# A change to a kernel

A Trainium2 kernel in raw Bass. Each change is traced through the code before it is run; then its result is given, and at the end why.

## The inputs

From the reference program:

~~~python
kernel_name = 'mk_xattn_ffn_d2_seqx_r8_a98c64'
~~~

The reference program's inputs, by name, type and shape:

~~~text
x: float32 [4, 256, 256]
ctx_1024: float32 [4, 256, 128]
L0_xattn_in_proj_w: float32 [256, 128]
L0_xattn_conv_w: float32 [256, 4]
L0_xattn_conv_b: float32 [256]
L0_xattn_x_proj_w: float32 [40, 256]
L0_xattn_dt_proj_w: float32 [256, 8]
L0_xattn_dt_proj_b: float32 [256]
L0_xattn_A_log: float32 [256, 16]
L0_xattn_D: float32 [256]
L0_ffn_norm1_w: float32 [256]
L0_ffn_norm2_w: float32 [256]
L0_ffn_wq: float32 [256, 2048]
L0_ffn_wk: float32 [256, 512]
L0_ffn_wv: float32 [256, 512]
L0_ffn_wo: float32 [2048, 256]
L0_ffn_gate_w: float32 [256, 8]
L0_ffn_w1: float32 [8, 256, 512]
L0_ffn_w3: float32 [8, 256, 512]
L0_ffn_w2: float32 [8, 512, 256]
L1_xattn_Wq: float32 [128, 128]
L1_xattn_bq: float32 [128]
L1_xattn_Wk: float32 [128, 128]
L1_xattn_bk: float32 [128]
L1_ffn_gate_w: float32 [1024, 256]
L1_ffn_gate_b: float32 [1024]
L1_ffn_val_w: float32 [1024, 256]
L1_ffn_val_b: float32 [1024]
L1_ffn_out_w: float32 [256, 1024]
L1_ffn_out_b: float32 [256]
~~~

## The kernel

This version passes the check below. Parts that the changes do not touch are left out, as marked.

~~~python
import math
from contextlib import ExitStack
import numpy as np
import concourse.bass as bass
from concourse import mybir
F32 = mybir.dt.float32
F32R = mybir.dt.float32r
BF16 = mybir.dt.bfloat16
U32 = mybir.dt.uint32
ALU = mybir.AluOpType
ACT = mybir.ActivationFunctionType
AX = mybir.AxisListType.X
P = 128
B, S, D, C = 4, 256, 256, 128
T = B * S
NT = T // P
KD = D // P
DI, NS, DC, DR = 256, 16, 4, 8
EH = DI // P
H, KV, HD = 16, 4, 128
NP = H // 2
E, F = 8, 512
FT = F // P
HID = 4 * D
HT = HID // P
EPS = 1e-5
# ... lines 27 to 29 left out
WE = KD * F * 2 + FT * D
COLS = dict(conv_w=(0, EH * DC), conv_b=(8, EH), dt_b=(10, EH), D=(12, EH), A_log=(14, EH * NS),
            norm1=(46, KD), norm2=(48, KD), bq=(50, 1), bk=(51, 1))
NCOLS = 60
def counts(*names):
    return {name: n + 1 for n, name in enumerate(names)}
FILLS = 13
# ... lines 37 to 39 left out
PE_M = counts(*[("x", h, c) for h, c in HC], *[("qk1", j, c) for j, c in HC], ("absw",), ("bc", 0), ("bc", 1), ("dt", 0), ("dt", 1),
              *[("energy", b) for b in range(B)], *[("delta", h, c) for h, c in HC],
              *[("p1T", b) for b in range(B)], *[("yT", b) for b in range(B)])
ACT_M = counts(("sqrt",), *[("x", h, c) for h, c in HC], *[("qk1", j, c) for j, c in HC],
               *[("absw", i) for i in range(3)], ("u", 0), ("u", 1), ("z",), ("dt", 0), ("dt", 1), ("A",), ("A_neg",),
               *[("p1", t) for t in range(NT)], ("abs", 0), ("abs", 1), ("exp", 0), ("exp", 1), ("ln", 0), ("ln", 1),
               *[("p1T", b) for b in range(B)])
DVE_M = counts(("stats",), ("aggr",), ("var",), ("rstd",), ("ln_z",), *[("tap", h, k) for h in range(EH) for k in range(DC)],
               ("diag", 0), ("diag", 1), ("gam",), ("gam_r",),
               ("part1",), ("rest1",), ("part2",), ("rest2",), ("part3",),
# ... lines 50 to 55 stand in the diff
    ctx = ExitStack()
    with ctx:
        def sb(name, shape, dt=F32, stack=ctx):
            return stack.enter_context(nc.sbuf_tensor(name, shape, dt))
        def sem(name):
            return ctx.enter_context(nc.semaphore(name))
        x_tok = sb("x_tok", [P, NT, D])
        x_hat = sb("x_hat", [P, NT, D])
        ident_s = sb("ident_s", [P, P])
        ident_b = sb("ident_b", [P, P], BF16)
        mask_s = sb("mask_s", [P, P], BF16)
        ones = sb("ones", [P, P])
        col = sb("col", [P, NCOLS])
# ... lines 69 to 71 left out
        bias_o = sb("bias_o", [P, D])
        stats = sb("stats", [P, NT, 6])
        mv = sb("mv", [P, NT, 2])
        sd = sb("sd", [P, NT])
        rstd = sb("rstd", [P, NT])
        rr = sb("rr", [P, NT])
        var = sb("var", [P, NT])
# ... lines 79 to 84 stand in the diff
        wv_s = sb("wv_s", [P, KD, KV * HD], stack=late)
        cos_s = sb("cos_s", [P, S], stack=late)
        sin_s = sb("sin_s", [P, S], stack=late)
        l1_raw = sb("l1_raw", [P, 3, KD * HID], stack=late)
# ... lines 89 to 110 left out
        weighed = sb("weighed", [P, EH, T], stack=mam)
# ... lines 112 to 125 left out
        oT = sb("oT", [P, NP, 2, S], stack=late)
# ... lines 127 to 130 left out
        l1_t = sb("l1_t", [P, 2, 512], stack=late)
        late.close()
        moe = ExitStack()
# ... lines 134 to 142 stand in the diff
        top_f = sb("top_f", [P, NT, 8], stack=moe)
# ... lines 144 to 157 stand in the diff
        xq = sb("xq", [P, 2, D], BF16, stack=fin)
        xqT = sb("xqT", [P, 2, KD, P], BF16, stack=fin)
        x_n = sb("x_n", [P, 2, D], stack=fin)
# ... lines 161 to 172 left out
        def c_of(name, i=0):
            a = COLS[name][0] + i
            return col[:, a:a + 1]
        ld_x, ld_ctx, ld_small, ld_att, ld_l1, ld_wo, ld_gw = (
            sem(n) for n in ("ld_x", "ld_ctx", "ld_small", "ld_att", "ld_l1", "ld_wo", "ld_gw"))
        ld_w = [sem("ld_w0"), sem("ld_w1")]
        stored = sem("stored")
        pe_m, act_m, dve_m, pool_m = (sem(n) for n in ("pe_m", "act_m", "dve_m", "pool_m"))
        pe_b, pe_c, act_b, act_c, act_decay, dve_drive, dve_state, pool_w, pe_y = (
            sem(n) for n in ("pe_b", "pe_c", "act_b", "act_c", "act_decay", "dve_drive", "dve_state", "pool_w", "pe_y"))
        ln_dve, ln_act = sem("ln_dve"), sem("ln_act")
        a_xn, a_fill, a_free, a_xfree, a_rope, a_s, a_rmax, a_max, a_exp, a_inv, a_norm, a_pT_ps, a_pT, a_o_ps, a_o, a_wo, a_h = (
            sem(n) for n in ("a_xn", "a_fill", "a_free", "a_xfree", "a_rope", "a_s", "a_rmax", "a_max", "a_exp", "a_inv",
                             "a_norm", "a_pT_ps", "a_pT", "a_o_ps", "a_o", "a_wo", "a_h"))
        q_t1, q_t2, q_w = sem("q_t1"), sem("q_t2"), sem("q_w")
# ... lines 188 to 193 stand in the diff
                             "f_silu", "f_biased", "f_hid"))
        f_hmax, f_hscale, f_hround, f_hq, f_hT, f_hTs, f_y, f_sum, f_done = (
            sem(n) for n in ("f_hmax", "f_hscale", "f_hround", "f_hq", "f_hT", "f_hTs", "f_y", "f_sum", "f_done"))
        block = ctx.enter_context(nc.Block())
        def bank(n, a=0, b=512):
            return ps[:, n, a:b]
# ... lines 200 to 202 left out
        def _(sp):
            sp.dma_start(x_tok[:], x).then_inc(ld_x, 16)
            for dst, src in ((ctx_s, ctxT), (w_in_s, w_inT), (col, cols)):
                sp.dma_start(dst[:], src).then_inc(ld_ctx, 16)
# ... lines 207 to 212 stand in the diff
                sp.dma_start(dst[:], src).then_inc(ld_att, 16)
            for dst, src in ((bias_s[:, 0, :], gate1_b), (bias_s[:, 1, :], val1_b), (bias_o[:], out1_b)):
# ... lines 215 to 228 stand in the diff
            sp.wait_ge(stored, 16)
        @block.gpsimd
        def _(pool):
            pool.memset(pre[:, :, :, 0:DC - 1], 0.0).then_inc(pool_m, 1)
            pool.memset(decay[:], 0.0).then_inc(pool_m, 1)
            pool.memset(ones[:], 1.0).then_inc(pool_m, 1)
            def weigh(n, k, first):
# ... lines 236 to 247 left out
            def divide(b, p):
                pool.wait_ge(a_inv, b * NP + (p + 1))
# ... lines 250 to 254 left out
            def batch(b, more):
                for p in range(NP):
                    if p + 1 < NP:
                        divide(b, p + 1)
                if more:
                    divide(b + 1, 0)
            divide(0, 0)
# ... lines 262 to 276 stand in the diff
                pool.wait_ge(f_biased, n + 1)
                pool.wait_ge(f_silu, n + 1)
                pool.tensor_tensor(hid_f[:, k, :], gate_f[:, k, :], val_f[:, k, :], ALU.mult).then_inc(f_hid, 1)
            with pool.Fori(0, NT // 2) as j:
# ... lines 281 to 283 left out
        def _(act):
            act.wait_ge(dve_m, DVE_M[("var",)])
            act.activation(sd[:], var[:], ACT.Sqrt).then_inc(act_m, 1)
            act.wait_ge(ld_ctx, 48)
            for h, c in HC:
                act.wait_ge(pe_m, PE_M[("x", h, c)])
                act.activation(pre[:, h, 2 * c:2 * c + 2, DC - 1:], bank(2 * h + c).rearrange("p (b s) -> p b s", s=S),
                               ACT.Copy).then_inc(act_m, 1)
            for j, c in HC:
                act.wait_ge(pe_m, PE_M[("qk1", j, c)])
                act.activation(weighed[:, j, 512 * c:512 * c + 512], bank(4 + 2 * j + c), ACT.Identity,
                               bias=c_of("bq", j)).then_inc(act_m, 1)
            act.wait_ge(ld_l1, 48)
            for i in range(3):
                if i:
                    act.wait_ge(act_m, ACT_M[("absw", i - 1)])
                act.activation(b_row[:].rearrange("p a t -> p (a t)"), l1_raw[:, i, :], ACT.Abs,
                               accum_out=gam_p[:, i:i + 1]).then_inc(act_m, 1)
            for h in range(EH):
                act.wait_ge(dve_m, DVE_M[("tap", h, DC - 1)])
                act.activation(u[:, h, :], drive[:, h, :], ACT.Silu, bias=c_of("conv_b", h)).then_inc(act_m, 1)
            act.wait_ge(dve_m, DVE_M[("ln_z",)])
            act.activation(z[:], z[:], ACT.Silu).then_inc(act_m, 1)
            for c in range(2):
                act.wait_ge(pe_m, PE_M[("dt", c)])
                act.activation(dt_lo[:, 512 * c:512 * c + 512], ps[0:DR, 2 + c, :], ACT.Copy).then_inc(act_m, 1)
            a0 = COLS["A_log"][0]
            act.activation(A_neg[:], col[:, a0:a0 + EH * NS], ACT.Exp).then_inc(act_m, 1)
            act.wait_ge(act_m, ACT_M[("A",)])
            act.activation(A_neg[:], A_neg[:], ACT.Copy, scale=-1.0).then_inc(act_m, 1)
            act.wait_ge(dve_m, DVE_M[("neg1",)])
            for t in range(NT):
                act.wait_ge(pe_m, PE_M[("energy", t // 2)])
                act.activation(du[:].rearrange("p a t -> p (a t)")[:, t * S:(t + 1) * S], bank(4 + t // 2, t % 2 * S, t % 2 * S + S),
                               ACT.Exp, bias=neg1[:, t:t + 1], accum_out=sum1[:, t:t + 1]).then_inc(act_m, 1)
# ... lines 319 to 328 left out
            for b in range(B):
                act.wait_ge(pe_m, PE_M[("p1T", b)])
                act.activation(att1[:, :, b, :], bank(4 + b).rearrange("p (h m) -> p h m", h=2), ACT.Copy).then_inc(act_m, 1)
            def scan(n, k, first):
# ... lines 333 to 335 left out
                act.activation(b_row[:, k, :], ps[:, 0:2, :].rearrange("p c t -> p (c t)"), ACT.Copy).then_inc(act_b, 1)
# ... lines 337 to 353 left out
            for i in range(2):
                act.wait_ge(ln_dve, [3, 7][i])
                act.activation(sd[:], var[:], ACT.Sqrt).then_inc(ln_act, 1)
            def transposed(b):
                act.wait_ge(a_fill, b * FILLS + 1)
# ... lines 359 to 361 left out
            def values(b):
                for t in range(2):
                    act.wait_ge(a_fill, b * FILLS + (6 + t))
                    act.activation(v_s[:, t, :], bank(t), ACT.Copy).then_inc(a_xfree, 1)
            def exps(b, p):
                act.wait_ge(a_max, b * NP + (p + 1))
                for q, (lo, hi) in enumerate(((0, P), (P, 3 * P))):
                    for m in range(2):
                        i = 2 * q + m
# ... lines 371 to 376 stand in the diff
                    act.activation(probsT[:, p % 2, :], ps[:, 5:7, :].rearrange("p c t -> p (c t)")[:, 0:768], ACT.Copy)\
                        .then_inc(a_pT, 1)
                    act.wait_ge(a_o_ps, b * NP + (p + 1))
                    act.activation(oT[:, p, :, :].rearrange("p a s -> p (a s)"), bank(7), ACT.Copy).then_inc(a_o, 1)
                    if p + 2 < NP:
# ... lines 382 to 387 stand in the diff
                    exps(b + 1, 1)
            transposed(0)
            values(0)
            exps(0, 0)
            exps(0, 1)
# ... lines 393 to 416 stand in the diff
                act.wait_ge(t_pe, i + 1)
                act.activation(x3T[:, i // 2, i % 2 * 512:i % 2 * 512 + 512], bank(i), ACT.Copy).then_inc(t_act, 1)
            act.wait_ge(t_dve, 13)
            act.activation(sd[:], var[:], ACT.Sqrt).then_inc(t_act, 1)
            def turned_x(n, k):
                act.wait_ge(f_xT, n + 1)
                act.activation(xqT[:, k, :, :], ps_b(4)[:, 0:D].rearrange("p (a t) -> p a t", a=KD), ACT.Copy).then_inc(f_xTs, 1)
            def front(n, k, ahead):
# ... lines 425 to 428 left out
                act.activation(gate_f[:, k, :], gate_f[:, k, :], ACT.Silu).then_inc(f_silu, 1)
                if ahead:
                    turned_x(n + 2, k)
            def back(n, k):
                act.wait_ge(f_hscale, n + 1)
                act.activation(hid_r[:, k, :], hid_f[:, k, :], ACT.Identity, scale=g_h[:, k, 2:3], bias=round_s[:]).then_inc(f_hround, 1)
                act.wait_ge(f_hT, n + 1)
                act.activation(hqT[:, k, :, :], ps_b(5).rearrange("p (a t) -> p a t", a=HT), ACT.Copy).then_inc(f_hTs, 1)
# ... lines 437 to 451 left out
        def _(pe):
            def mm(dst, lhsT, rhs, start=True, stop=True):
                return pe.matmul(dst, lhsT, rhs, start=start, stop=stop, skip_group_check=True)
            def mm3(dst, left, right, start, stop):
                (a_hi, a_lo), (b_hi, b_lo) = left, right
                mm(dst, a_lo, b_hi, start, False)
                mm(dst, a_hi, b_lo, False, False)
                return mm(dst, a_hi, b_hi, False, stop)
# ... lines 460 to 536 left out
            def heads(b, i):
# ... lines 538 to 548 left out
                last.then_inc(a_fill, 1)
            def values(b, t):
# ... lines 551 to 553 left out
                last.then_inc(a_fill, 1)
            def scores(b, p):
                pe.wait_ge(a_rope, b * 10 + (p + 5))
                pe.wait_ge(a_exp, b * NP + (p + 1))
# ... lines 558 to 566 left out
                last.then_inc(a_s, 1)
            def turn_probabilities(b, p):
                pe.wait_ge(a_norm, b * NP + (p + 3))
                pe.wait_ge(a_pT, b * NP + (p + 1))
                if p == 0:
                    pe.wait_ge(a_h, b + 1)
# ... lines 573 to 577 left out
            def sums_of_values(b, p):
                pe.wait_ge(a_pT, b * NP + (p + 2))
                pe.wait_ge(a_o, b * NP + (p + 1))
                kv = p // 2
                mm(bank(7), v_s[:, 0, kv * HD:(kv + 1) * HD], probsT[:, p % 2, 0:512], True, False)
                mm(bank(7).rearrange("p (m q) -> p m q", m=2)[:, :, P:S], v_s[:, 1, kv * HD:(kv + 1) * HD],
                   probsT[:, p % 2, 512:768].rearrange("p (m q) -> p m q", m=2), False, True).then_inc(a_o_ps, 1)
            def project_out(t):
# ... lines 586 to 591 stand in the diff
                        heads(b, 5 + p)
                    turn_probabilities(b, p)
                    if p + 2 < NP:
                        scores(b, p + 2)
                    if p > 5 and more:
                        heads(b + 1, p - 6)
                    sums_of_values(b, p)
                    if p == 5 and more:
                        transposed(b + 1)
                if more:
                    heads(b + 1, 2)
# ... lines 603 to 608 stand in the diff
                    heads(b + 1, 4)
                    scores(b + 1, 0)
                    scores(b + 1, 1)
# ... lines 612 to 618 left out
            scores(0, 0)
            scores(0, 1)
            pe.wait_ge(ld_wo, 16)
# ... lines 622 to 663 stand in the diff
                    tile = i % 2 * 4 + t
                    last = pe.transpose(bank(i, t * P, t * P + P), x_hat[:, tile, i // 2 * P:i // 2 * P + P], ident_s[:])
                last.then_inc(t_pe, 1)
            for b in range(B):
                pe.wait_ge(t_act, 4 + b // 2)
                for t in range(2):
                    for nh in range(2):
                        a = b * S + t * P
# ... lines 672 to 720 left out
        def _(dve):
# ... lines 722 to 754 left out
                dve.tensor_scalar(diag_D[:, h, :], ident_s[:], c_of("D", h), None, ALU.mult).then_inc(dve_m, 1)
# ... lines 756 to 850 left out
            def normed(b, first):
                if not first:
                    dve.wait_ge(a_fill, b * FILLS + (1 - FILLS))
                for t in range(2):
                    dve.tensor_scalar(xn[:, t, :], x_hat[:, bass.ds(b * 2 + t, 1), :].rearrange("p a d -> p (a d)"),
                                      rr[:, bass.ds(b * 2 + t, 1)], None, ALU.mult).then_inc(a_xn, 1)
            def rope(b, i):
                dve.wait_ge(a_fill, b * FILLS + (ROPE_FILL[i] + 1))
# ... lines 859 to 871 left out
            def maxima(b, p):
                dve.wait_ge(a_s, b * NP + (p + 1))
# ... lines 874 to 876 left out
                dve.wait_ge(a_rmax, b * NP + (p + 1))
                dve.tensor_scalar(neg_max[:, p % 2, :], row_max[:, p % 2, :], -SM, None, ALU.mult).then_inc(a_max, 1)
            def inverse(b, p):
                dve.wait_ge(a_exp, b * NP + (p + 3))
                dve.wait_ge(a_norm, b * NP + (p + 1))
                dve.reciprocal(row_inv[:, p % 2, :], row_sum[:, p % 2, :]).then_inc(a_inv, 1)
            def ternary(b):
                for i in range(3):
                    n = b * 3 + (i + 1)
                    quarter = bass.ds(b * 512, 512)
                    dve.tensor_scalar(l1_t[:, 0, :], l1_raw[:, i, quarter], gam_r[:, i:i + 1], ROUND, ALU.mult, ALU.add)\
                        .then_inc(q_t1, 1)
                    dve.wait_ge(q_t1, n)
                    dve.tensor_scalar(l1_t[:, 1, :], l1_t[:, 0, :], ROUND, 1.0, ALU.subtract, ALU.min).then_inc(q_t2, 1)
# ... lines 891 to 896 stand in the diff
                        rope(b, 5 + p)
                    if p + 1 < NP:
                        inverse(b, p + 1)
                    if p + 2 < NP:
                        maxima(b, p + 2)
                    if p > 5 and more:
                        rope(b + 1, p - 6)
                    if p == 3 and more:
                        normed(b + 1, False)
                if more:
                    rope(b + 1, 2)
                    rope(b + 1, 3)
                    rope(b + 1, 4)
# ... lines 910 to 916 stand in the diff
            normed(0, True)
            for i in range(5):
                rope(0, i)
# ... lines 920 to 1000 stand in the diff
            dve.reciprocal(rstd[:], sd[:]).then_inc(t_dve, 1)
            dve.wait_ge(t_dve, 4)
            for t in range(NT):
                last = dve.tensor_scalar(x_hat[:, t, :], x_tok[:, t, :], mv[:, t, 0:1], rstd[:, t:t + 1], ALU.subtract, ALU.mult)
                if t % 4 == 3:
                    last.then_inc(t_dve, 1)
            E
            for b in range(B):
                dve.wait_ge(t_pe, 5 + b)
                xb = x_tok[:, 2 * b:2 * b + 2, :].rearrange("p t d -> p (t d)")
                dve.tensor_tensor(xb, bank(4 + b), xb, ALU.add).then_inc(t_dve, 1)
# ... lines 1012 to 1014 left out
            dve.reciprocal(rstd[:], sd[:]).then_inc(t_dve, 1)
            dve.wait_ge(t_dve, 14)
            def largest(n, k, src, g, done):
                dve.tensor_reduce(g[:, 0:1], src, AX, ALU.max, apply_absolute_value=True).then_inc(done, 1)
                dve.wait_ge(done, n * 3 + 1)
                dve.tensor_scalar(g[:, 0:1], g[:, 0:1], 1e-5, None, ALU.max).then_inc(done, 1)
                dve.wait_ge(done, n * 3 + 2)
                dve.reciprocal(g[:, 1:2], g[:, 0:1]).then_inc(done, 1)
                dve.wait_ge(done, n * 3 + 3)
            def quantise_x(n, k, first):
# ... lines 1025 to 1033 left out
                dve.tensor_scalar(g[:, 2:3], g[:, 1:2], 127.0, None, ALU.mult).then_inc(f_xscale, 1)
# ... lines 1035 to 1037 left out
                dve.tensor_scalar(xq_f[:, k, :], x_n[:, k, :], g[:, 2:3], ROUND, ALU.mult, ALU.add).then_inc(f_xround, 1)
                dve.wait_ge(f_xround, n + 1)
                dve.tensor_scalar(xq[:, k, :], xq_f[:, k, :], ROUND, None, ALU.subtract).then_inc(f_ready, 1)
# ... lines 1041 to 1083 left out
def kernel(**inputs):
# ... lines 1085 to 1090 left out
    def put(name, v):
        lo, n = COLS[name]
# ... lines 1093 to 1105 left out
    experts = np.concatenate([
        np.stack([_columns(w, KD) for w in a["L0_ffn_w1"]]).reshape(E, P, KD * F),
        np.stack([_columns(w, KD) for w in a["L0_ffn_w3"]]).reshape(E, P, KD * F),
        np.stack([_columns(w, FT) for w in a["L0_ffn_w2"]]).reshape(E, P, FT * D)], axis=2)
# ... lines 1110 to 1132 left out
~~~

## The check

Each version is built for the chip and then run in the instruction-level simulator with its race detector on. The run must end, and the outputs must be finite and agree with the reference within bounds. A version can fail by a data race, a semaphore race, a deadlock, NaN or inf, wrong values, a read of memory that it has not written, or a refusal by the build. The simulator fills memory that was never written with NaN and refuses most reads of bytes that still belong to an earlier tile.

## Change 1, to the kernel above

~~~diff
--- before.py
+++ after.py
@@ -50,6 +50,12 @@
                ("max1",), ("neg1",), ("inv1",), ("norm1",),
                *[(n, h) for h in range(EH) for n in ("one_t", "err_t", "relu", "sum", "delta", "du")],
                *[("y", h, c) for h, c in HC], *[("x1", b) for b in range(B)])
+PE_X = counts(("xT", 0), ("xT", 1), ("logits",))
+ACT_X = counts(*[("square", t) for t in range(6)], ("root", 0), ("hi", 0, 0), ("hi", 0, 1), ("square", 6), ("square", 7),
+               ("root", 1), ("hi", 1, 0), ("hi", 1, 1), ("exp",))
+DVE_X = counts(("gw_hi",), ("gw_lo",), ("var", 0), ("inv", 0), ("scaled", 0), ("lo", 0, 0), ("lo", 0, 1),
+               ("var", 1), ("inv", 1), ("scaled", 1), ("lo", 1, 0), ("lo", 1, 1), ("logits",), ("top",), ("top_i",), ("top_f",),
+               ("hot", 0), ("hot", 1), ("gap",), ("sum",), ("first",), ("second",), ("weighed", 0), ("weighed", 1), ("route",))
 POOL_M = counts(("pads",), ("decay",), ("ones",))
 def program(nc, x, ctxT, w_inT, xprojT, dt_wT, cols, wq, wk, wv, wo, gate_w, experts, wqk1,
             gate1T, val1T, out1T, gate1_b, val1_b, out1_b, ident, ident_bf, mask_bf, bc_rows, cos, sin, out):
@@ -79,6 +85,9 @@
         gam_p = sb("gam_p", [P, 3])
         gam = sb("gam", [P, 3])
         gam_r = sb("gam_r", [P, 3])
+        gw_s = sb("gw_s", [P, KD, E])
+        gw_hi = sb("gw_hi", [P, KD, E], F32R)
+        gw_lo = sb("gw_lo", [P, KD, E], F32R)
         late = ExitStack()
         wq_s = sb("wq_s", [P, KD, H * HD], stack=late)
         wk_s = sb("wk_s", [P, KD, KV * HD], stack=late)
@@ -134,9 +143,6 @@
         xt = sb("xt", [P, NT, D], stack=moe)
         xt_hi = sb("xt_hi", [P, KD, T], F32R, stack=moe)
         xt_lo = sb("xt_lo", [P, KD, T], F32R, stack=moe)
-        gw_s = sb("gw_s", [P, KD, E], stack=moe)
-        gw_hi = sb("gw_hi", [P, KD, E], F32R, stack=moe)
-        gw_lo = sb("gw_lo", [P, KD, E], F32R, stack=moe)
         logits = sb("logits", [P, NT, E], stack=moe)
         top = sb("top", [P, NT, 8], stack=moe)
         top_i = sb("top_i", [P, NT, 8], U32, stack=moe)
@@ -144,14 +150,18 @@
         hot = sb("hot", [P, 2, NT, E], stack=moe)
         route = sb("route", [P, NT, E], stack=moe)
         prob = sb("prob", [P, 4, NT], stack=moe)
-        w_raw = sb("w_raw", [P, 2, WE], stack=moe)
-        w_hi = sb("w_hi", [P, 2, WE], F32R, stack=moe)
-        w_lo = sb("w_lo", [P, 2, WE], F32R, stack=moe)
+        w_raw0 = sb("w_raw0", [P, WE], stack=moe)
+        w_hi0 = sb("w_hi0", [P, WE], F32R, stack=moe)
+        h_hi = sb("h_hi", [P, 2, FT, 512], F32R, stack=moe)
+        w_lo0 = sb("w_lo0", [P, WE], F32R, stack=moe)
+        w_raw1 = sb("w_raw1", [P, WE], stack=moe)
+        w_hi1 = sb("w_hi1", [P, WE], F32R, stack=moe)
+        w_lo1 = sb("w_lo1", [P, WE], F32R, stack=moe)
         gate_a = sb("gate_a", [P, 2, 512], stack=moe)
         prod = sb("prod", [P, 2, 512], stack=moe)
-        h_hi = sb("h_hi", [P, 2, FT, 512], F32R, stack=moe)
         h_lo = sb("h_lo", [P, 2, FT, 512], F32R, stack=moe)
         moe.close()
+        w_raw, w_hi, w_lo = (w_raw0, w_raw1), (w_hi0, w_hi1), (w_lo0, w_lo1)
         fin = ExitStack()
         x3T = sb("x3T", [P, KD, T], stack=fin)
         xq_f = sb("xq_f", [P, 2, D], stack=fin)
@@ -188,6 +198,7 @@
         m_dve, m_act, m_pe = sem("m_dve"), sem("m_act"), sem("m_pe")
         e_whi, e_wlo, e_used, e_h1, e_h3, e_silu, e_prod, e_hhi, e_hlo, e_out, e_acc = (
             sem(n) for n in ("e_whi", "e_wlo", "e_used", "e_h1", "e_h3", "e_silu", "e_prod", "e_hhi", "e_hlo", "e_out", "e_acc"))
+        e_base = sem("e_base")
         t_dve, t_act, t_pe = sem("t_dve"), sem("t_act"), sem("t_pe")
         f_norm, f_xmax, f_xscale, f_xround, f_ready, f_xT, f_xTs, f_gv, f_gate, f_val, f_silu, f_biased, f_hid = (
             sem(n) for n in ("f_norm", "f_xmax", "f_xscale", "f_xround", "f_ready", "f_xT", "f_xTs", "f_gv", "f_gate", "f_val",
@@ -207,6 +218,7 @@
             for dst, src in ((wqk1_s, wqk1), (xproj_s, xprojT), (dt_w_s, dt_wT), (rows_s, bc_rows), (ident_s, ident),
                              (ident_b, ident_bf), (mask_s, mask_bf)):
                 sp.dma_start(dst[:], src).then_inc(ld_small, 16)
+            sp.dma_start(gw_s[:], gate_w).then_inc(ld_gw, 16)
             for i, src in enumerate((gate1T, val1T, out1T)):
                 sp.dma_start(l1_raw[:, i, :], src).then_inc(ld_l1, 16)
             for dst, src in ((wq_s, wq), (wk_s, wk), (wv_s, wv), (cos_s, cos), (sin_s, sin)):
@@ -215,14 +227,14 @@
                 sp.dma_start(dst, src.partition_broadcast(P)).then_inc(ld_att, 16)
             sp.wait_ge(dve_m, DVE_M[("x1", B - 1)])
             sp.dma_start(wo_s[:], wo).then_inc(ld_wo, 16)
-            sp.wait_ge(a_h, B + 1)
-            sp.dma_start(gw_s[:], gate_w).then_inc(ld_gw, 16)
-            for e in range(2):
-                sp.dma_start(w_raw[:, e, :], experts[e]).then_inc(ld_w[e], 16)
+            sp.wait_ge(q_w, 3 * B)
+            sp.dma_start(w_raw[0][:], experts[0]).then_inc(ld_w[0], 16)
+            sp.wait_ge(a_s, B * NP)
+            sp.dma_start(w_raw[1][:], experts[1]).then_inc(ld_w[1], 16)
             with sp.Fori(1, E // 2) as j:
                 for k in range(2):
                     sp.wait_ge(e_wlo, j * 2 + (k - 1))
-                    sp.dma_start(w_raw[:, k, :], experts[bass.ds(j * 2 + k, 1)].rearrange("a p n -> p (a n)"))\
+                    sp.dma_start(w_raw[k][:], experts[bass.ds(j * 2 + k, 1)].rearrange("a p n -> p (a n)"))\
                         .then_inc(ld_w[k], 16)
             sp.wait_ge(f_done, NT)
             sp.dma_start(out, x_tok[:]).then_inc(stored, 16)
@@ -262,15 +274,20 @@
             with pool.Fori(0, B - 1) as b:
                 batch(b, True)
             batch(B - 1, False)
-            with pool.Fori(0, E // 2) as j:
-                for k in range(2):
-                    pool.wait_ge(ld_w[k], j * 16 + 16)
-                    pool.wait_ge(e_used, j * 2 + (k + 1))
-                    pool.tensor_tensor(w_hi[:, k, :], w_raw[:, k, :], ones[:, 0:1].to_broadcast([P, WE]), ALU.mult)\
-                        .then_inc(e_whi, 1)
-                    pool.wait_ge(e_whi, j * 2 + (k + 1))
-                    pool.tensor_tensor(w_lo[:, k, :], w_raw[:, k, :], w_hi[:, k, :].bitcast(F32), ALU.subtract)\
-                        .then_inc(e_wlo, 1)
+            def split(j, k):
+                pool.wait_ge(ld_w[k], j * 16 + 16)
+                pool.wait_ge(e_used, j * 2 + (k + 1))
+                pool.tensor_tensor(w_hi[k][:], w_raw[k][:], ones[:, 0:1].to_broadcast([P, WE]), ALU.mult).then_inc(e_whi, 1)
+                pool.wait_ge(e_whi, j * 2 + (k + 1))
+                pool.tensor_tensor(w_lo[k][:], w_raw[k][:], w_hi[k][:].bitcast(F32), ALU.subtract).then_inc(e_wlo, 1)
+            split(0, 0)
+            pool.wait_ge(a_o_ps, B * NP)
+            split(0, 1)
+            pool.wait_ge(a_h, B + 1)
+            pool.tensor_tensor(x_tok[:], x_tok[:], x_hat[:], ALU.add).then_inc(e_base, 1)
+            with pool.Fori(1, E // 2) as j:
+                split(j, 0)
+                split(j, 1)
             def tile(n, k):
                 pool.wait_ge(f_val, n + 1)
                 pool.tensor_tensor(val_f[:, k, :], val_f[:, k, :], bias_s[:, 1, :], ALU.add).then_inc(f_biased, 1)
@@ -371,6 +388,16 @@
                         last = act.activation(probs[:, p % 2, m, lo:hi], bank(1 + 2 * (p % 2) + m, lo, hi), ACT.Exp, scale=SM,
                                               bias=neg_max[:, p % 2, i:i + 1], accum_out=row_sum[:, p % 2, i:i + 1])
                 last.then_inc(a_exp, 1)
+            def squares(tiles, first):
+                if first:
+                    act.wait_ge(a_fill, B * FILLS)
+                    act.wait_ge(a_h, B)
+                for t in tiles:
+                    act.activation(xt[:, t, :], x_hat[:, t, :], ACT.Square, accum_out=var[:, t:t + 1]).then_inc(m_act, 1)
+            def high(c):
+                for kd in range(KD):
+                    act.activation(xt_hi[:, kd, c * 512:c * 512 + 512], bank(4 * c + kd), ACT.Copy, scale=c_of("norm2", kd))\
+                        .then_inc(m_act, 1)
             def batch(b, more):
                 for p in range(NP):
                     act.wait_ge(a_pT_ps, b * NP + (p + 1))
@@ -382,6 +409,8 @@
                         exps(b, p + 2)
                     if p == 5 and more:
                         transposed(b + 1)
+                    if p > 5 and not more:
+                        squares(range(3 * (p - 6), 3 * (p - 6) + 3), p == 6)
                 if more:
                     values(b + 1)
                     exps(b + 1, 0)
@@ -393,24 +422,31 @@
             with act.Fori(0, B - 1) as b:
                 batch(b, True)
             batch(B - 1, False)
+            act.wait_ge(m_dve, DVE_X[("var", 0)])
+            act.activation(sd[:, 0:6], var[:, 0:6], ACT.Sqrt).then_inc(m_act, 1)
+            act.wait_ge(m_pe, PE_X[("xT", 0)])
+            high(0)
             act.wait_ge(a_h, B + 1)
-            for t in range(NT):
-                act.activation(xt[:, t, :], x_hat[:, t, :], ACT.Square, accum_out=var[:, t:t + 1]).then_inc(m_act, 1)
-            act.wait_ge(m_dve, 1)
-            act.activation(sd[:], var[:], ACT.Sqrt).then_inc(m_act, 1)
-            for i in range(4):
-                act.wait_ge(m_pe, i + 1)
-                act.activation(xt_hi[:, i // 2, i % 2 * 512:i % 2 * 512 + 512], bank(i), ACT.Copy, scale=c_of("norm2", i // 2))\
-                    .then_inc(m_act, 1)
-            act.wait_ge(m_dve, 24)
-            act.activation(prob[:, 1, :], prob[:, 0, :], ACT.Exp).then_inc(m_act, 1)
-            with act.Fori(0, E // 2) as j:
-                for k in range(2):
-                    for g in range(8):
-                        n = j * 16 + (8 * k + g)
-                        act.wait_ge(e_h1, n + 1)
-                        act.wait_ge(e_prod, n + 1)
-                        act.activation(gate_a[:, g % 2, :], bank(2 * (g % 2)), ACT.Silu).then_inc(e_silu, 1)
+            squares((6, 7), False)
+            act.wait_ge(m_dve, DVE_X[("var", 1)])
+            act.activation(sd[:, 6:8], var[:, 6:8], ACT.Sqrt).then_inc(m_act, 1)
+            def expert(j, k, first=False):
+                for g in range(8):
+                    n = j * 16 + (8 * k + g)
+                    act.wait_ge(e_h1, n + 1)
+                    act.wait_ge(e_prod, n + 1)
+                    act.activation(gate_a[:, g % 2, :], bank(2 * (g % 2)), ACT.Silu).then_inc(e_silu, 1)
+                    if first and g == 1:
+                        act.wait_ge(m_pe, PE_X[("xT", 1)])
+                        high(1)
+                if first:
+                    act.wait_ge(m_dve, DVE_X[("gap",)])
+                    act.activation(prob[:, 1, :], prob[:, 0, :], ACT.Exp).then_inc(m_act, 1)
+            expert(0, 0, True)
+            expert(0, 1)
+            with act.Fori(1, E // 2) as j:
+                expert(j, 0)
+                expert(j, 1)
             act.wait_ge(t_dve, 3)
             act.activation(sd[:], var[:], ACT.Sqrt).then_inc(t_act, 1)
             for i in range(4):
@@ -586,6 +622,13 @@
                 for h in range(H):
                     last = mm(bank(6, t * D, t * D + D), oT[:, h // 2, h % 2, t * P:t * P + P], wo_s[:, h, :], h == 0, h == H - 1)
                 return last
+            def turn_input(tiles):
+                for tile in tiles:
+                    for kd in range(KD):
+                        last = pe.transpose(bank(4 * (tile // 4) + kd, tile % 4 * P, tile % 4 * P + P), xt[:, tile, kd * P:kd * P + P],
+                                            ident_s[:])
+                if tile % 4 == 3:
+                    last.then_inc(m_pe, 1)
             def batch(b, more):
                 for p in range(NP):
                     if p < 5:
@@ -603,6 +646,11 @@
                     heads(b + 1, 3)
                 pe.wait_ge(a_o, b * NP + (NP + 1))
                 project_out(0)
+                if not more:
+                    pe.wait_ge(m_dve, DVE_X[("scaled", 0)])
+                    pe.wait_ge(a_exp, B * NP + 2)
+                    turn_input(range(4))
+                    turn_input(range(4, 6))
                 if more:
                     values(b + 1, 0)
                     values(b + 1, 1)
@@ -622,42 +670,45 @@
             with pe.Fori(0, B - 1) as b:
                 batch(b, True)
             batch(B - 1, False)
-            for i in range(4):
-                pe.wait_ge(m_dve, 2 + 4 * (i % 2) + 4)
-                for t in range(4):
-                    tile = i % 2 * 4 + t
-                    last = pe.transpose(bank(i, t * P, t * P + P), xt[:, tile, i // 2 * P:i // 2 * P + P], ident_s[:])
-                last.then_inc(m_pe, 1)
-            pe.wait_ge(m_dve, 16)
-            for t in range(NT):
-                for kd in range(KD):
-                    last = mm3(bank(4, t * E, t * E + E), (xt_hi[:, kd, t * P:t * P + P], xt_lo[:, kd, t * P:t * P + P]),
-                               (gw_hi[:, kd, :], gw_lo[:, kd, :]), kd == 0, kd == KD - 1)
-            last.then_inc(m_pe, 1)
-            with pe.Fori(0, E // 2) as j:
-                for k in range(2):
-                    pe.wait_ge(e_wlo, j * 2 + (k + 1))
-                    for g in range(8):
-                        c, ft = g // 4, g % 4
-                        n = j * 16 + (8 * k + g)
-                        for i, (free, done) in enumerate(((e_silu, e_h1), (e_prod, e_h3))):
-                            pe.wait_ge(free, n + 1)
+            def expert(j, k, first=False):
+                pe.wait_ge(e_wlo, j * 2 + (k + 1))
+                for g in range(8):
+                    c, ft = g // 4, g % 4
+                    n = j * 16 + (8 * k + g)
+                    if first and g == 2:
+                        pe.wait_ge(m_dve, DVE_X[("scaled", 1)])
+                        turn_input((6, 7))
+                    if first and g % 4 == 0:
+                        pe.wait_ge(m_dve, DVE_X[("lo", c, 1)])
+                    for i, (free, done) in enumerate(((e_silu, e_h1), (e_prod, e_h3))):
+                        pe.wait_ge(free, n + 1)
+                        for kd in range(KD):
+                            a = (i * KD + kd) * F + ft * P
+                            last = mm3(bank(2 * (g % 2) + i), (w_hi[k][:, a:a + P], w_lo[k][:, a:a + P]),
+                                       (xt_hi[:, kd, c * 512:c * 512 + 512], xt_lo[:, kd, c * 512:c * 512 + 512]),
+                                       kd == 0, kd == KD - 1)
+                        last.then_inc(done, 1)
+                    if first and g == 4:
+                        for t in range(NT):
                             for kd in range(KD):
-                                a = (i * KD + kd) * F + ft * P
-                                last = mm3(bank(2 * (g % 2) + i), (w_hi[:, k, a:a + P], w_lo[:, k, a:a + P]),
-                                           (xt_hi[:, kd, c * 512:c * 512 + 512], xt_lo[:, kd, c * 512:c * 512 + 512]),
-                                           kd == 0, kd == KD - 1)
-                            last.then_inc(done, 1)
-                    for c in range(2):
-                        pe.wait_ge(e_hlo, j * 16 + (8 * k + 4 * c + 4))
-                        for t in range(4):
-                            for ft in range(FT):
-                                a = 2 * KD * F + ft * D
-                                last = mm3(bank(4 + 2 * c + t // 2, t % 2 * D, t % 2 * D + D),
-                                           (h_hi[:, c, ft, t * P:t * P + P], h_lo[:, c, ft, t * P:t * P + P]),
-                                           (w_hi[:, k, a:a + D], w_lo[:, k, a:a + D]), ft == 0, ft == FT - 1)
-                            if t % 2:
-                                last.then_inc(e_used if (c, t) == (1, 3) else e_out, 1)
+                                last = mm3(bank(7, t * E, t * E + E), (xt_hi[:, kd, t * P:t * P + P], xt_lo[:, kd, t * P:t * P + P]),
+                                           (gw_hi[:, kd, :], gw_lo[:, kd, :]), kd == 0, kd == KD - 1)
+                        last.then_inc(m_pe, 1)
+                for c in range(2):
+                    pe.wait_ge(e_hlo, j * 16 + (8 * k + 4 * c + 4))
+                    for t in range(4):
+                        for ft in range(FT):
+                            a = 2 * KD * F + ft * D
+                            last = mm3(bank(4 + 2 * c + t // 2, t % 2 * D, t % 2 * D + D),
+                                       (h_hi[:, c, ft, t * P:t * P + P], h_lo[:, c, ft, t * P:t * P + P]),
+                                       (w_hi[k][:, a:a + D], w_lo[k][:, a:a + D]), ft == 0, ft == FT - 1)
+                        if t % 2:
+                            last.then_inc(e_used if (c, t) == (1, 3) else e_out, 1)
+            expert(0, 0, True)
+            expert(0, 1)
+            with pe.Fori(1, E // 2) as j:
+                expert(j, 0)
+                expert(j, 1)
             for i in range(4):
                 pe.wait_ge(t_dve, 5 + i % 2)
                 for t in range(4):
@@ -891,6 +942,22 @@
                     dve.wait_ge(q_t2, n)
                     dve.tensor_scalar(l1_q[:, i, quarter], l1_t[:, 1, :], -1.0, None, ALU.max).then_inc(q_w, 1)
                     dve.wait_ge(q_w, n)
+            def input_scale(i):
+                lo, hi = ((0, 6), (6, NT))[i]
+                dve.wait_ge(m_act, ACT_X[("square", hi - 1)])
+                dve.tensor_scalar(var[:, lo:hi], var[:, lo:hi], 1.0 / D, EPS, ALU.mult, ALU.add).then_inc(m_dve, 1)
+                dve.wait_ge(m_act, ACT_X[("root", i)])
+                dve.reciprocal(rr[:, lo:hi], sd[:, lo:hi]).then_inc(m_dve, 1)
+                dve.wait_ge(m_dve, DVE_X[("inv", i)])
+                for t in range(lo, hi):
+                    last = dve.tensor_scalar(xt[:, t, :], x_hat[:, t, :], rr[:, t:t + 1], None, ALU.mult)
+                last.then_inc(m_dve, 1)
+            def input_low(c):
+                for kd in range(KD):
+                    dve.wait_ge(m_act, ACT_X[("hi", c, kd)])
+                    dve.scalar_tensor_tensor(out=xt_lo[:, kd, c * 512:c * 512 + 512], in0=bank(4 * c + kd), scalar=c_of("norm2", kd),
+                                             in1=xt_hi[:, kd, c * 512:c * 512 + 512].bitcast(F32), op0=ALU.mult, op1=ALU.subtract)\
+                        .then_inc(m_dve, 1)
             def batch(b, more):
                 for p in range(NP):
                     if p < 5:
@@ -910,7 +977,10 @@
                     maxima(b + 1, 0)
                     maxima(b + 1, 1)
                     inverse(b + 1, 0)
-                ternary(b)
+                    ternary(b + 1)
+                else:
+                    input_scale(0)
+                    input_low(0)
                 dve.wait_ge(a_wo, b + 1)
                 xb = x_hat[:, bass.ds(b * 2, 2), :].rearrange("p t d -> p (t d)")
                 dve.tensor_tensor(xb, bank(6), xb, ALU.add).then_inc(a_h, 1)
@@ -920,81 +990,80 @@
             maxima(0, 0)
             maxima(0, 1)
             inverse(0, 0)
+            ternary(0)
+            dve.wait_ge(ld_gw, 16)
+            dve.tensor_copy(gw_hi[:], gw_s[:]).then_inc(m_dve, 1)
+            dve.wait_ge(m_dve, DVE_X[("gw_hi",)])
+            dve.tensor_tensor(gw_lo[:], gw_s[:], gw_hi[:].bitcast(F32), ALU.subtract).then_inc(m_dve, 1)
             with dve.Fori(0, B - 1) as b:
                 batch(b, True)
             batch(B - 1, False)
-            dve.wait_ge(m_act, NT)
-            dve.tensor_scalar(var[:], var[:], 1.0 / D, EPS, ALU.mult, ALU.add).then_inc(m_dve, 1)
-            dve.wait_ge(m_act, 9)
-            dve.reciprocal(rr[:], sd[:]).then_inc(m_dve, 1)
-            dve.wait_ge(m_dve, 2)
-            for t in range(NT):
-                dve.tensor_scalar(xt[:, t, :], x_hat[:, t, :], rr[:, t:t + 1], None, ALU.mult).then_inc(m_dve, 1)
-            dve.wait_ge(ld_gw, 16)
-            dve.tensor_copy(gw_hi[:], gw_s[:]).then_inc(m_dve, 1)
-            dve.wait_ge(m_dve, 11)
-            dve.tensor_tensor(gw_lo[:], gw_s[:], gw_hi[:].bitcast(F32), ALU.subtract).then_inc(m_dve, 1)
-            for i in range(4):
-                dve.wait_ge(m_act, 10 + i)
-                a = i % 2 * 512
-                dve.scalar_tensor_tensor(out=xt_lo[:, i // 2, a:a + 512], in0=bank(i), scalar=c_of("norm2", i // 2),
-                                         in1=xt_hi[:, i // 2, a:a + 512].bitcast(F32), op0=ALU.mult, op1=ALU.subtract)\
-                    .then_inc(m_dve, 1)
-            dve.tensor_tensor(x_tok[:], x_tok[:], x_hat[:], ALU.add).then_inc(m_dve, 1)
-            dve.wait_ge(m_pe, 5)
-            dve.tensor_copy(logits[:].rearrange("p t e -> p (t e)"), bank(4, 0, NT * E)).then_inc(m_dve, 1)
-            dve.wait_ge(m_dve, 18)
-            for t in range(NT):
-                last = dve.max(top[:, t, :], logits[:, t, :])
-            last.then_inc(m_dve, 1)
-            dve.wait_ge(m_dve, 19)
-            for t in range(NT):
-                last = dve.max_index(top_i[:, t, :], top[:, t, :], logits[:, t, :])
-            last.then_inc(m_dve, 1)
-            dve.wait_ge(m_dve, 20)
-            dve.tensor_copy(top_f[:], top_i[:]).then_inc(m_dve, 1)
-            dve.wait_ge(m_dve, 21)
-            lane_b = col[:, NCOLS - E:NCOLS].unsqueeze(1).to_broadcast([P, NT, E])
-            for i in range(2):
-                dve.tensor_tensor(hot[:, i, :, :], top_f[:, :, i:i + 1].to_broadcast([P, NT, E]), lane_b, ALU.is_equal)\
-                    .then_inc(m_dve, 1)
-            dve.wait_ge(m_dve, 23)
-            dve.tensor_tensor(prob[:, 0, :], top[:, :, 1], top[:, :, 0], ALU.subtract).then_inc(m_dve, 1)
-            dve.wait_ge(m_act, 14)
-            dve.tensor_scalar(prob[:, 2, :], prob[:, 1, :], 1.0, None, ALU.add).then_inc(m_dve, 1)
-            dve.wait_ge(m_dve, 25)
-            dve.reciprocal(prob[:, 2, :], prob[:, 2, :]).then_inc(m_dve, 1)
-            dve.wait_ge(m_dve, 26)
-            dve.tensor_tensor(prob[:, 3, :], prob[:, 1, :], prob[:, 2, :], ALU.mult).then_inc(m_dve, 1)
-            dve.wait_ge(m_dve, 27)
-            for i in range(2):
-                dve.tensor_tensor(hot[:, i, :, :], hot[:, i, :, :], prob[:, 2 + i, :].unsqueeze(2).to_broadcast([P, NT, E]),
-                                  ALU.mult).then_inc(m_dve, 1)
-            dve.wait_ge(m_dve, 29)
-            dve.tensor_tensor(route[:], hot[:, 0, :, :], hot[:, 1, :, :], ALU.add).then_inc(m_dve, 1)
-            dve.wait_ge(m_dve, 30)
-            with dve.Fori(0, E // 2) as j:
-                for k in range(2):
-                    for g in range(8):
-                        c, ft = g // 4, g % 4
-                        n = j * 16 + (8 * k + g)
-                        dve.wait_ge(e_silu, n + 3)
-                        dve.wait_ge(e_h3, n + 1)
-                        dve.tensor_tensor(prod[:, g % 2, :], gate_a[:, g % 2, :], bank(2 * (g % 2) + 1), ALU.mult)\
-                            .then_inc(e_prod, 1)
-                        dve.wait_ge(e_prod, n + 3)
-                        dve.tensor_copy(h_hi[:, c, ft, :], prod[:, g % 2, :]).then_inc(e_hhi, 1)
-                        dve.wait_ge(e_hhi, n + 1)
-                        dve.tensor_tensor(h_lo[:, c, ft, :], prod[:, g % 2, :], h_hi[:, c, ft, :].bitcast(F32), ALU.subtract)\
-                            .then_inc(e_hlo, 1)
-                    for t in range(NT):
-                        if t == NT - 2:
-                            dve.wait_ge(e_used, j * 2 + (k + 3))
-                        elif t % 2 == 0:
-                            dve.wait_ge(e_out, j * 6 + (3 * k + t // 2 + 1))
-                        dve.scalar_tensor_tensor(out=x_tok[:, t, :], in0=bank(4 + t // 2, t % 2 * D, t % 2 * D + D),
-                                                 scalar=route[:, t, bass.ds(j * 2 + k, 1)], in1=x_tok[:, t, :],
-                                                 op0=ALU.mult, op1=ALU.add).then_inc(e_acc, 1)
+            input_scale(1)
+            def choose():
+                dve.wait_ge(m_dve, DVE_X[("logits",)])
+                for t in range(NT):
+                    last = dve.max(top[:, t, :], logits[:, t, :])
+                last.then_inc(m_dve, 1)
+                dve.wait_ge(m_dve, DVE_X[("top",)])
+                for t in range(NT):
+                    last = dve.max_index(top_i[:, t, :], top[:, t, :], logits[:, t, :])
+                last.then_inc(m_dve, 1)
+                dve.wait_ge(m_dve, DVE_X[("top_i",)])
+                dve.tensor_copy(top_f[:], top_i[:]).then_inc(m_dve, 1)
+                dve.wait_ge(m_dve, DVE_X[("top_f",)])
+                lane_b = col[:, NCOLS - E:NCOLS].unsqueeze(1).to_broadcast([P, NT, E])
+                for i in range(2):
+                    dve.tensor_tensor(hot[:, i, :, :], top_f[:, :, i:i + 1].to_broadcast([P, NT, E]), lane_b, ALU.is_equal)\
+                        .then_inc(m_dve, 1)
+                dve.wait_ge(m_dve, DVE_X[("hot", 1)])
+                dve.tensor_tensor(prob[:, 0, :], top[:, :, 1], top[:, :, 0], ALU.subtract).then_inc(m_dve, 1)
+                dve.wait_ge(m_act, ACT_X[("exp",)])
+                dve.tensor_scalar(prob[:, 2, :], prob[:, 1, :], 1.0, None, ALU.add).then_inc(m_dve, 1)
+                dve.wait_ge(m_dve, DVE_X[("sum",)])
+                dve.reciprocal(prob[:, 2, :], prob[:, 2, :]).then_inc(m_dve, 1)
+                dve.wait_ge(m_dve, DVE_X[("first",)])
+                dve.tensor_tensor(prob[:, 3, :], prob[:, 1, :], prob[:, 2, :], ALU.mult).then_inc(m_dve, 1)
+                dve.wait_ge(m_dve, DVE_X[("second",)])
+                for i in range(2):
+                    dve.tensor_tensor(hot[:, i, :, :], hot[:, i, :, :], prob[:, 2 + i, :].unsqueeze(2).to_broadcast([P, NT, E]),
+                                      ALU.mult).then_inc(m_dve, 1)
+                dve.wait_ge(m_dve, DVE_X[("weighed", 1)])
+                dve.tensor_tensor(route[:], hot[:, 0, :, :], hot[:, 1, :, :], ALU.add).then_inc(m_dve, 1)
+                dve.wait_ge(m_dve, DVE_X[("route",)])
+            def expert(j, k, first=False):
+                for g in range(8):
+                    c, ft = g // 4, g % 4
+                    n = j * 16 + (8 * k + g)
+                    dve.wait_ge(e_silu, n + 3)
+                    dve.wait_ge(e_h3, n + 1)
+                    dve.tensor_tensor(prod[:, g % 2, :], gate_a[:, g % 2, :], bank(2 * (g % 2) + 1), ALU.mult)\
+                        .then_inc(e_prod, 1)
+                    dve.wait_ge(e_prod, n + 3)
+                    dve.tensor_copy(h_hi[:, c, ft, :], prod[:, g % 2, :]).then_inc(e_hhi, 1)
+                    dve.wait_ge(e_hhi, n + 1)
+                    dve.tensor_tensor(h_lo[:, c, ft, :], prod[:, g % 2, :], h_hi[:, c, ft, :].bitcast(F32), ALU.subtract)\
+                        .then_inc(e_hlo, 1)
+                    if first and g == 1:
+                        input_low(1)
+                    if first and g == 5:
+                        dve.wait_ge(m_pe, PE_X[("logits",)])
+                        dve.tensor_copy(logits[:].rearrange("p t e -> p (t e)"), bank(7, 0, NT * E)).then_inc(m_dve, 1)
+                if first:
+                    choose()
+                    dve.wait_ge(e_base, 1)
+                for t in range(NT):
+                    if t == NT - 2:
+                        dve.wait_ge(e_used, j * 2 + (k + 3))
+                    elif t % 2 == 0:
+                        dve.wait_ge(e_out, j * 6 + (3 * k + t // 2 + 1))
+                    dve.scalar_tensor_tensor(out=x_tok[:, t, :], in0=bank(4 + t // 2, t % 2 * D, t % 2 * D + D),
+                                             scalar=route[:, t, bass.ds(j * 2 + k, 1)], in1=x_tok[:, t, :],
+                                             op0=ALU.mult, op1=ALU.add).then_inc(e_acc, 1)
+            expert(0, 0, True)
+            expert(0, 1)
+            with dve.Fori(1, E // 2) as j:
+                expert(j, 0)
+                expert(j, 1)
             dve.wait_ge(e_acc, E * NT)
             statistics(t_dve, 0)
             dve.wait_ge(t_act, 1)
~~~

### Trace

**Step 1. Inventory, in diff order.**
- Count tables `PE_X`, `ACT_X`, `DVE_X` name values of `m_pe`, `m_act`, `m_dve`.
- `gw_s`, `gw_hi`, `gw_lo` leave stack `moe` for the permanent region.
- `w_raw`, `w_hi`, `w_lo` become two tensors each. `h_hi` moves between `w_hi0` and `w_lo0`.
- Semaphore `e_base` is new.
- SP: the `gw_s` load is early; `w_raw[0]` is loaded after `q_w >= 3 * B`, `w_raw[1]` after `a_s >= B * NP`.
- Pool: `split`, and the base add into `x_tok`.
- ACT: `squares` inside the last batch, `high(c)`, and a peeled first expert.
- PE: `turn_input` into banks 0, 1, 4, 5; logits into bank 7; expert 0 peeled.
- DVE: `input_scale`, `input_low`, `ternary` one batch ahead, `choose`, a peeled expert.

**Step 2. Semaphore numbers.**
`DVE_X`: gw_hi 1, gw_lo 2, var0 3, inv0 4, scaled0 5, lo(0,0) 6, lo(0,1) 7, var1 8, inv1 9, scaled1 10, lo(1,0) 11, lo(1,1) 12, logits 13. DVE issues gw_hi and gw_lo in the prologue, `input_scale(0)` and `input_low(0)` in batch 3, `input_scale(1)` after it, `input_low(1)` at g=1, and logits at g=5. The order agrees.

`ACT_X`: squares 1 to 6, root 7, hi 8 and 9, squares 10 and 11, root 12, hi 13 and 14, exp 15. ACT issues six squares at p=6 and p=7, Sqrt, `high(0)`, two squares, Sqrt, `high(1)` at g=1, then Exp. It agrees.

In `turn_input` the `if tile % 4 == 3` stands after the loop: `range(4)` ends at 3 and increments, `range(4, 6)` ends at 5 and does not, `(6, 7)` increments. PE then raises logits as 3, matching `PE_X`.

**Step 3. Can the last batch deadlock?**
`squares` waits `a_fill >= B * FILLS` and `a_h >= B`. The final wait `a_h >= B + 1` stands for four batch adds, so `a_h` starts one ahead and equals 4 once batch 2 has finished. PE's last batch issues its last `heads` at p=4, before ACT's p=6. DVE `input_scale(0)` then gets its squares; PE gets `scaled`; ACT gets `xT` 0; DVE `input_low(0)` gets both `hi` values. PE proceeds to the second projection without needing DVE's later add. No cycle appears in the printed lines.

**Step 4. PSUM.**
Do the transposes meet scores being read? `scores(0, 0)` needs `a_exp >= 1`, and `inverse` uses `b * NP + (p + 3)`, so `a_exp` carries an offset of 2. The wait `a_exp >= 34` covers all exps. Banks 5 and 6 held transposed probabilities: ACT copies them before its last `a_o`, which PE awaited.

In the first expert, banks 0 and 1 are held by `lo(0,1)`. Tiles 6 and 7 go to banks 4 and 5 at g=2, and `input_low(1)` reads those before `lo(1,1)`, which PE awaits at g=4. Logits in bank 7 are copied at DVE g=5, before the `e_hlo` value of g=7 that releases the down products into bank 7. ACT on bank 1 and DVE on bank 0 are different banks.

**Step 5. SBUF aliasing: bytes of `late` and `moe`.**
Both stacks begin after the same permanent tensors, since `late.close()` precedes `moe`. All their leading allocations are printed. Bytes from the common base in `late`:
- `wq_s` 2*2048*4 = 16384: 0 to 16384.
- `wk_s` 4096: to 20480.
- `wv_s` 4096: to 24576.
- `cos_s` 1024: to 25600.
- `sin_s` 1024: 25600 to 26624.
- `l1_raw` 3*2048*4 = 24576: 26624 to 51200.

In the new `moe`:
- `xt` 8192: 0 to 8192.
- `xt_hi` 8192: to 16384.
- `xt_lo` 8192: to 24576.
- `logits`, `top`, `top_i`, `top_f` at 256 each: to 25600.
- `hot` 512, `route` 256, `prob` 128: to 26496.
- `w_raw0` 3072*4 = 12288: 26496 to 38784.
- `w_hi0`: 38784 to 51072.

Every size is a multiple of 128 bytes, so small alignment padding changes nothing. Before the change the three gate tensors added 3*64 = 192 bytes and `w_raw` began at 26688, beyond `sin_s`. Now `w_raw0` begins 128 bytes before the end of `sin_s`. Its first 32 words are columns 224 to 255 of `sin_s`.

**Step 6. Is `sin_s` dead when the load starts?**
The load waits `sp.wait_ge(q_w, 3 * B)`, that is 12. `ternary(0)` in the prologue gives 3. Loop trip b=0 runs `ternary(1)`: 6. Trip b=1: 9. Trip b=2 runs `ternary(3)`: 12. So the wait opens inside batch 2, before batch 3 begins on DVE.

Batch 3 still executes `rope(b, 5 + p)` for p = 0 to 4, rotations 5 to 9. The body of `rope` is left out in part, but `sin_s` is the rotary sine table, shaped [P, S] for the S=256 positions, and rotations 5 to 9 are the remaining heads over those positions. The next wait on SP, `a_s >= B * NP`, stands after the first load and does not hold it. Nothing else orders this DMA behind those five ropes.

The Trainium skill's SBUF page puts DMA and engines on separate ports, so no hardware arbitration between them holds this DMA back.

**Step 7. The remaining overlaps.**
`w_raw0` over `l1_raw` is ordered by `q_w`. `xt` over `wq_s` follows the complete `a_fill`. `xt_hi` over `wq_s` and `xt_lo` over `wk_s` and `wv_s` also follow the last heads and values. The small tensors over `cos_s` and `sin_s` are written by DVE after its ropes. `w_hi0` stays inside `l1_raw`. The placement of `h_hi`, `w_lo0` and `w_raw1` over other late tensors cannot be settled, as those lines are left out.

**Step 8. Operands and route.**
The Pool operands are all SBUF, as the PSUM page requires. Each new PSUM reader has one PSUM input. `e_base` is awaited before the first accumulation into `x_tok`, so that closes.

**Step 9. Weighing.**
Numbering, progress and PSUM hold. The load of `experts[0]` writes the last 128 bytes of `sin_s` with no order against the ropes of batch 3. This holds on every schedule, and the detector should meet it as a DMA write against DVE reads before any wrong value is compared. The forecast is a data race; the residual doubt is the unprinted body of `rope`.

Verdict before the run: it fails with a data race (chance of passing: 7 in 100).

### Result

The version failed with a data race.

~~~text
RaceCondition: Single-core race (core 0)
READ(sin_s) without proper synchronization with prior op WRITE(w_raw0) that updates ld_w0 to 16, but this READ only waited on ld_w0 >= 0. The prior op is SDMA packets on HWDGE queue of SP (qSPDynamicHW) engines 0,1,2,3,4,5,6,7,8,9,10,11,12,13,14,15 (#24 on engine 0).
Prior Instruction I-78 :  SP DMACopy wait:S[q_w]>=12 out=[dt.float32@w_raw0_set:[[3072, 128], [1, 3072]]] in=[dt.float32@in_experts_set:[[3072, 128], [1, 3072]]] queue=qSPDynamicHW mode=Copy oob_is_err=True cce_op=AluOpType.bypass single_packet=False ant_dge_precooked=True  update:S[ld_w0]+=16
Current Instruction I-3571 : DVE TensorTensor out=[dt.float32@rope_b_set+512:[[1024, 64], [1, 512]]] in=[dt.float32@ps_set+262144:[[4096, 64], [1, 512]], dt.float32@sin_s_set+16384:[[256, 64], [0, 2], [1, 256]]] op=AluOpType.mult 
~~~

## Trying a fix

Steps 5 and 6 found this fault: `w_raw0`, whose DMA I-78 waited only for `q_w` at 12, overlaps the last 128 bytes of `sin_s`, which I-3571 reads. A 32-word gap starts `w_raw0` at 26624, exactly where `l1_raw` begins, and keeps the early load.

~~~diff
--- before.py
+++ after.py
@@ -151,4 +151,5 @@
         route = sb("route", [P, NT, E], stack=moe)
         prob = sb("prob", [P, 4, NT], stack=moe)
+        moe_gap = sb("moe_gap", [P, 32], stack=moe)
         w_raw0 = sb("w_raw0", [P, WE], stack=moe)
         w_hi0 = sb("w_hi0", [P, WE], F32R, stack=moe)
~~~

With the gap, `w_raw0` spans 26624 to 38912 and `w_hi0` spans 38912 to 51200, which together are exactly `l1_raw`, covered by the `q_w` wait. The gap is never accessed. `h_hi` now starts just past `l1_raw`. Later `moe` tensors move by 128 bytes over left-out `late` tensors, and the total may grow by as much. A second overlap around `w_lo0` or `w_raw1` remains the main doubt, so a pass is likely but not certain. Chance of passing: 80 in 100.

The patched version passed the check.

The run confirms that 32 words clear the race and show no second fault; the patched version was not run on a chip. The patch cures it by placement, for 128 bytes a partition, and keeps the early load. Moving `sp.wait_ge(a_s, B * NP)` before the first load would likely clear the reported race too, but give up that overlap.

## Why change 1 failed

The address rule comes from the code: `late.close()` lets `moe` reuse the same bytes, so a write into `moe` must be ordered after the last use of whatever `late` tensor lay there. Before the change `w_raw` began beyond `sin_s`, and its load waited `sp.wait_ge(a_h, B + 1)`, after every rope.

A chip would likely be harmed too. The DMA page of the Trainium skill says that any semaphore wait for a DMA happens on the issuing sequencer before dispatch, and no wait on SP holds this write behind the ropes, so expert weights would likely serve as sines. That is not run.

The trace in hindsight. The forecast was right, and by the real cause: the overlap of step 5 and the early wait of step 6 both recount correctly.

Step 7 is false where it says "The small tensors over `cos_s` and `sin_s` are written by DVE": `prob[:, 1, :]`, which lies over `sin_s`, is written by ACT's Exp. It is still ordered after the ropes, through `DVE_X[("gap",)]`.

Step 6 inferred the `sin_s` read from the left-out body of `rope`; the message confirms it. Step 7 left open where `h_hi`, `w_lo0` and `w_raw1` fall over other `late` tensors. The patched version shows no fault there in the simulator, with those tensors 128 bytes higher.

To carry over. When tensors shift within a stack that reuses another stack's bytes, or a write into it is moved earlier, add up both layouts in bytes and check that the write is ordered after the last use of every old tensor it touches, however small the overlap.
